# A change to a kernel

A Trainium2 kernel in raw Bass. Each change is traced through the code before it is run; then its result is given, and at the end why.

## The inputs

From the reference program:

~~~python
kernel_name = 'mk_macaron_d1_jaxref_r8_368061'
_drawn_inputs = setup_inputs
def setup_inputs(seed: int=0):
    np.random.seed(seed)
    _w = jnp.asarray
    def _L0_attn_setup():
        import jax, jax.numpy as jnp
        import numpy as np
        B, T, D = (8, 512, 128)
        def log_g(x):
            return jnp.where(x >= 0, jnp.log(jnp.maximum(x, 0) + 0.5), -jax.nn.softplus(-x))
        key = jax.random.key(seed)
        kx, kf, ki, kh = jax.random.split(key, 4)
        s = 1.0 / np.sqrt(D).astype(np.float32)
        return {'x': jax.random.normal(kx, (B, T, D), dtype=jnp.float32), 'Wf': jax.random.normal(kf, (D, D), dtype=jnp.float32) * s, 'Wi': jax.random.normal(ki, (D, D), dtype=jnp.float32) * s, 'Wh': jax.random.normal(kh, (D, D), dtype=jnp.float32) * s}
    _L0_attn_in = _L0_attn_setup()
    def _L0_ffn_setup():
        import jax, jax.numpy as jnp
        import numpy as np
        EPS = 1e-08
        def _ternary_linear(x, w):
            alpha = jnp.mean(jnp.abs(w))
            w_t = jnp.sign(w) * (jnp.abs(w) > 0.5 * alpha).astype(w.dtype)
            w_q = w + jax.lax.stop_gradient(w_t - w)
            d = x.shape[-1]
            rms = jnp.sqrt(jnp.sum(x * x, axis=-1, keepdims=True)) / jnp.sqrt(jnp.asarray(d, x.dtype))
            x_norm = x / (rms + EPS)
            return jnp.einsum('bsd,fd->bsf', x_norm, w_q)
        key = jax.random.key(seed)
        k1, k2, k3 = jax.random.split(key, 3)
        d_model, d_ff = (128, 512)
        B, S = (4, 512)
        x = jax.random.normal(k1, (B, S, d_model), dtype=jnp.float32)
        w_up = jax.random.normal(k2, (d_ff, d_model), dtype=jnp.float32) * 0.02
        w_down = jax.random.normal(k3, (d_model, d_ff), dtype=jnp.float32) * 0.02
        return {'x': x, 'w_up': w_up, 'w_down': w_down}
    _L0_ffn_in = _L0_ffn_setup()
    _d = {'L0_attn_x': _L0_attn_in['x'], 'L0_attn_Wf': _L0_attn_in['Wf'], 'L0_attn_Wi': _L0_attn_in['Wi'], 'L0_attn_Wh': _L0_attn_in['Wh'], 'L0_ffn_w_up': _L0_ffn_in['w_up'], 'L0_ffn_w_down': _L0_ffn_in['w_down']}
    _x0 = _d['L0_attn_x']
    _d['L0_attn_x'] = jax.random.normal(jax.random.fold_in(jax.random.key(seed), 1), (32, 256, 128), dtype=_x0.dtype)
    del _x0
    return _d
def setup_inputs(seed=0):
    import zlib
    import numpy as np
    out = dict(_drawn_inputs(seed))
    spreads = {}
    factors = {}
    for name, (base, spread) in spreads.items():
        noise = np.random.default_rng([zlib.crc32(name.encode()), seed]).standard_normal(out[name].shape)
        drawn = base * np.exp(spread * noise) if base else spread * noise
        out[name] = jnp.asarray(drawn.astype(out[name].dtype))
    for name, factor in factors.items():
        out[name] = (out[name] * factor).astype(out[name].dtype)
    return out
~~~

## The kernel

This version passes the check below. Parts that the changes do not touch are left out, as marked.

~~~python
from contextlib import ExitStack
import concourse.bass as bass
from concourse import mybir
F32 = mybir.dt.float32
F16 = mybir.dt.float16
BF16 = mybir.dt.bfloat16
ALU = mybir.AluOpType
ACT = mybir.ActivationFunctionType
AXIS = mybir.AxisListType
P = 128
TILES = 4
GT = TILES * P
LN_EPS = 1e-5
RMS_EPS = 1e-8
# ... lines 15 to 17 left out
BY_ACT = 4
HALF = P // 2
OFF_DIAGONAL = -float(2 ** 60)
def build_macaron(nc, x_in, w_f, w_i, w_h, w_up, w_down, x_out):
    batch, seq, d = x_in.shape
    dff = w_up.shape[0]
    chunks = dff // P
    tiles = batch * seq // P
    groups = tiles // TILES
    assert d == P and chunks == 4 and GT % seq == 0 and groups % 2 == 0
    x_src = x_in.rearrange("b s d -> (b s) d").rearrange("(n p) d -> p n d", p=P)
    x_dst = x_out.rearrange("b s d -> (b s) d").rearrange("(n p) d -> p n d", p=P)
    with ExitStack() as ctx:
        def sb(name, shape, dt=F32):
            return ctx.enter_context(nc.sbuf_tensor(name, shape, dt))
        def sem(name):
            return ctx.enter_context(nc.semaphore(name))
        X = sb("X", [P, tiles, d])
        ident = sb("ident", [P, P])
# ... lines 37 to 43 stand in the diff
        gate_raw = sb("gate_raw", [P, 3, d])
        below = sb("below", [P, dff])
        abs_junk = sb("abs_junk", [P, 2, dff])
        abs_sum = sb("abs_sum", [P, 2])
        limit = sb("limit", [P, 4])
        up_w = sb("up_w", [P, dff], F16)
        down_w = sb("down_w", [P, chunks, d], F16)
        down_w_half = sb("down_w_half", [P, chunks, d], F16)
        gate_w = sb("gate_w", [P, 3, d])
        st = sb("st", [P, 3, 2, TILES, 6])
        mv = [sb(f"mv{l}", [P, tiles, 3]) for l in range(3)]
        neg_mean = [sb(f"neg_mean{l}", [P, tiles]) for l in range(3)]
# ... lines 56 to 63 stand in the diff
        h_hi = sb("h_hi", [P, 2, chunks, GT], F16)
        h_lo = sb("h_lo", [P, 2, chunks, GT], F16)
        square_junk = sb("square_junk", [P, 2, TILES, P], BF16)
        ssq = sb("ssq", [P, 2, TILES])
        rms = sb("rms", [P, 2, TILES])
        rms_den = sb("rms_den", [P, 4, TILES])
        y_scale = sb("y_scale", [P, 4, TILES])
        xt = sb("xt", [P, 2, GT])
        sig_h = sb("sig_h", [P, 2, GT])
        sig_i = sb("sig_i", [P, 2, GT])
        cand = sb("cand", [P, 2, GT])
        inject = sb("inject", [P, 2, GT])
        hidden = sb("hidden", [P, 2, GT])
        T = ctx.enter_context(nc.psum_tensor("T", [P, GT], F32))
        G = ctx.enter_context(nc.psum_tensor("G", [P, TILES, P], F32))
        U01 = ctx.enter_context(nc.psum_tensor("U01", [P, 2, GT], F32))
        U23 = ctx.enter_context(nc.psum_tensor("U23", [P, 2, GT], F32))
        Y = ctx.enter_context(nc.psum_tensor("Y", [P, 2, TILES, d], F32))
        U = [U01, U23]
# ... lines 83 to 88 stand in the diff
            return T[:].rearrange("p (t e) -> p t e", e=P) if F == LAST else G
        def down_of(F):
            return U01[:, 0, :].rearrange("p (t d) -> p t d", d=d) if F == LAST else Y[:, F % 2]
        total = [G[:, 0, 0:1], U23[:, 1, 0:1]]
        x_loaded = [sem(f"x_loaded{g}") for g in range(groups)]
        x_stored = sem("x_stored")
        w_up_loaded, w_down_loaded, w_gate_loaded = sem("w_up_loaded"), sem("w_down_loaded"), sem("w_gate_loaded")
        consts_set, ident_zero = sem("consts_set"), sem("ident_zero")
        wsum_done, wtotal_done, limit_done = sem("wsum_done"), sem("wtotal_done"), sem("limit_done")
        mask_done = sem("mask_done")
        below_done, ternary_done = sem("below_done"), sem("ternary_done")
        w_turned, gate_taken = sem("w_turned"), sem("gate_taken")
        var_first, den_first, xn_first = sem("var_first"), sem("den_first"), sem("xn_first")
        stats_done = [sem(f"stats_done{l}") for l in range(3)]
        mv_done = [sem(f"mv_done{l}") for l in range(3)]
        var_set = [sem(f"var_set{l}") for l in range(3)]
        root_done = [sem(f"root_done{l}") for l in range(3)]
        den_done = [sem(f"den_done{l}") for l in range(3)]
        rstd_done = [sem(f"rstd_done{l}") for l in range(3)]
        shift_done = [None, sem("shift_done1"), sem("shift_done2")]
        xn_act_ready = sem("xn_act_ready")
        xn_ready, xt_ready, xt_taken, hi_ready = sem("xn_ready"), sem("xt_ready"), sem("xt_taken"), sem("hi_ready")
        up_ready, gelu_done = sem("up_ready"), sem("gelu_done")
        h_hi_done, h_lo_done, w_halved = sem("h_hi_done"), sem("h_lo_done"), sem("w_halved")
# ... lines 113 to 131 stand in the diff
        def _(sp):
            for g in range(groups):
                sp.dma_start(X[:, cols(g), :], x_src[:, cols(g), :]).then_inc(x_loaded[g], 16)
                if g == 1:
                    sp.dma_start(up_raw[:], w_up.rearrange("(c p) d -> p c d", p=P)).then_inc(w_up_loaded, 16)
                    sp.dma_start(down_raw[:], w_down).then_inc(w_down_loaded, 16)
                    for n, w in enumerate((w_h, w_i, w_f)):
                        sp.dma_start(gate_raw[:, n, :], w).then_inc(w_gate_loaded, 16)
            for g in range(groups - 2):
                sp.wait_ge(ffn_added, groups + g + 1)
                sp.dma_start(x_dst[:, cols(g), :], X[:, cols(g), :]).then_inc(x_stored, 16)
# ... lines 143 to 150 stand in the diff
            eng.memset(ident[:], 0.0).then_inc(ident_zero, 1)
            eng.memset(ones[:], 1.0).then_inc(consts_set, 1)
            eng.memset(half[:], 0.5).then_inc(consts_set, 1)
            eng.memset(minus_half[:], -0.5).then_inc(consts_set, 1)
            pool.wait_ge(ident_zero, 1)
            eng.affine_select(out=ident[:], in_=ident[:], compare_op=ALU.not_equal, fill=1.0, base=0,
                              pattern=[[-1, P]], channel_multiplier=1).then_inc(consts_set, 1)
            def gram_constants():
                eng.memset(ident16[:], 0.0).then_inc(ident_zero, 1)
                eng.memset(off_diag[:], OFF_DIAGONAL).then_inc(ident_zero, 1)
                pool.wait_ge(ident_zero, 3)
                eng.affine_select(out=ident16[:], in_=ident16[:], compare_op=ALU.not_equal, fill=1.0, base=0,
                                  pattern=[[-1, P]], channel_multiplier=1).then_inc(consts_set, 1)
                for n in range(2):
# ... lines 165 to 187 stand in the diff
                                  ALU.pow).then_inc(rstd_done[1], 1)
                pool.wait_ge(rstd_done[1], g + 1)
                eng.tensor_tensor(shift[1][:, cols(g)], neg_mean[1][:, cols(g)], rstd[1][:, cols(g)],
# ... lines 191 to 197 stand in the diff
                    c = g * TILES + t
                    m = eng.tensor_scalar(xn[:, n % 2, t, :], X[:, c, :], neg_mean[l][:, c:c + 1], rstd[l][:, c:c + 1],
                                          ALU.add, ALU.mult)
                m.then_inc(xn_ready, 1)
# ... lines 202 to 208 stand in the diff
            def inject_step(g):
                pool.wait_ge(cand_done, g + 1)
                pool.wait_ge(sig_done, 3 * g + 2)
                if g >= 2:
                    pool.wait_ge(scan_done, g - 1)
                eng.tensor_tensor(inject[:, g % 2, :], sig_i[:, g % 2, :], cand[:, g % 2, :], ALU.mult).then_inc(inject_done, 1)
            gram_constants()
            first_roots()
            ln_roots(0, 1)
            norm(1)
# ... lines 219 to 244 stand in the diff
            act.preload_act_table(ACT.Gelu)
            def weight_sum(n):
                act.wait_ge((w_up_loaded, w_down_loaded)[n], 16)
                eng.activation(abs_junk[:, n, :], down_raw[:] if n else up_raw[:].rearrange("p c d -> p (c d)"), ACT.Abs,
                               accum_out=abs_sum[:, n:n + 1]).then_inc(wsum_done, 1)
            def high_part(F):
# ... lines 251 to 254 left out
                eng.mul(xt_hi[:, F % 2, :], T[:], XN_SPLIT).then_inc(hi_ready, 1)
            def rnn_moments(g):
                act.wait_ge(mv_done[1], g + 1)
                if g >= 2:
                    act.wait_ge(rstd_done[1], g - 1)
                eng.activation(var_eps[:, g % 2, :], mv[1][:, cols(g), 1], ACT.Copy, bias=LN_EPS).then_inc(var_set[1], 1)
                eng.mul(neg_mean[1][:, cols(g)], mv[1][:, cols(g), 0], -1.0).then_inc(var_set[1], 1)
            def last_moments(g):
                act.wait_ge(mv_done[2], g + 1)
                eng.activation(mv[2][:, cols(g), 2], mv[2][:, cols(g), 1], ACT.Copy, bias=LN_EPS * RMS_EPS ** 2,
                               scale=RMS_EPS ** 2).then_inc(var_set[2], 1)
                eng.mul(neg_mean[2][:, cols(g)], mv[2][:, cols(g), 0], -1.0).then_inc(var_set[2], 1)
            def norm_tile(n, t):
# ... lines 268 to 271 left out
                eng.activation(xn[:, n % 2, t, :], X[:, c, :], ACT.Identity, bias=shift[l][:, c:c + 1],
                               scale=rstd[l][:, c:c + 1]).then_inc(xn_act_ready, 1)
            def gelu(F, part):
                act.wait_ge(up_ready, 2 * F + part + 1)
                eng.activation(U[part][:], U[part][:], ACT.Gelu, scale=1.0 / XN_SPLIT).then_inc(gelu_done, 1)
            def h_high(F, part):
                act.wait_ge(gelu_done, 2 * F + part + 1)
                if F >= 2:
                    act.wait_ge(down_done, F - 1)
                eng.mul(h_hi[:, F % 2, 2 * part:2 * part + 2, :], U[part][:], H_SPLIT).then_inc(h_hi_done, 1)
            def scale_rows(F):
                act.wait_ge(y_scale_done, F + 1)
                act.wait_ge(down_done, F + 1)
                for t in range(TILES):
                    m = eng.activation(scaled[:, t, :], down_of(F)[:, t, :], ACT.Identity, scale=y_scale[:, F % 4, t:t + 1])
                m.then_inc(scaled_done, 1)
            def gelu_chunk(c):
                if c == 0:
                    act.wait_ge(up_ready, 2 * LAST + 2)
                eng.activation(U[1][:, c, :], U[1][:, c, :], ACT.Gelu, scale=1.0 / XN_SPLIT).then_inc(gelu_done, 1)
            def h_high_chunk(c):
                act.wait_ge(gelu_done, 2 * LAST + 2 + c)
                eng.mul(h_hi[:, LAST % 2, 2 + c, :], U[1][:, c, :], H_SPLIT).then_inc(h_hi_done, 1)
            def copy_turned(g):
                act.wait_ge(xt_ready, groups + g + 1)
                if g >= 2:
                    act.wait_ge(gate_ready, 3 * (g - 1))
                eng.copy(xt[:, g % 2, :], T[:]).then_inc(xt_taken, 1)
            def gate(g, n):
# ... lines 301 to 308 stand in the diff
                elif n < 3 * groups:
                    high_part(n if n < groups else n - groups)
            def sum_squares(F):
                act.wait_ge(gram_done, F + 1)
                if F >= 2:
                    act.wait_ge(rms_ready, F - 1)
                for t in range(TILES):
                    m = eng.activation(square_junk[:, F % 2, t, 0:HALF], G[:, t, 0:HALF], ACT.Relu, accum_out=ssq[:, F % 2, t:t + 1])
                m.then_inc(ssq_done, 1)
            def ffn(F, n_next):
# ... lines 319 to 321 left out
                if F < LAST:
# ... lines 323 to 328 left out
                if F not in (0, groups) and not diagonal_by_max(F - 1):
                    sum_squares(F - 1)
            weight_sum(0)
            weight_sum(1)
            high_part(0)
            act.wait_ge(w_turned, 3)
# ... lines 335 to 341 stand in the diff
                turned(groups + r + 1)
                if by_both(groups + r + 2):
                    norm_tile(groups + r + 2, 2)
                gate(r, 0)
                gate(r, 1)
                if by_both(groups + r + 2):
                    norm_tile(groups + r + 2, 3)
# ... lines 349 to 354 stand in the diff
                    last_moments(r - 11)
            act.preload_act_table(ACT.Gelu)
            for k in range(groups):
                ffn(groups + k, 2 * groups + k + 1)
            scale_rows(LAST - 1)
            act.wait_ge(last_added, 2)
            eng.dma_start(x_dst[:, tiles - 2:tiles, :], X[:, tiles - 2:tiles, :]).then_inc(x_stored, 16)
        @block.tensor
        def _(pe):
# ... lines 364 to 371 left out
            def turn(n):
# ... lines 373 to 375 left out
                pe.wait_ge(xt_taken, n)
# ... lines 377 to 379 left out
            def up(F, part):
                n = F if F < groups else F + groups
                if part == 0:
                    pe.wait_ge(xt_taken, n + 1)
                if F == 0:
                    pe.wait_ge(ternary_done, 1)
                elif F == groups:
                    pe.wait_ge(sig_done, 3 * groups - 4 + 2 * part)
                    pe.wait_ge(cand_done, groups - 1 + part)
                    if part == 1:
                        pe.wait_ge(scan_done, groups - 1)
                else:
                    pe.wait_ge(h_lo_done, 2 * F + part - 1)
                for c in range(2):
                    f0 = (2 * part + c) * P
                    pe.matmul(U[part][:, c, :], up_w[:, f0:f0 + P], xt_hi[:, F % 2, :], start=True, stop=False)
# ... lines 396 to 427 stand in the diff
                    pe.wait_ge(w_halved, 1)
                if 2 <= F < LAST and 0 in rows:
                    pe.wait_ge(ffn_added, F - 1)
                for t in rows:
                    for c in range(chunks):
# ... lines 433 to 452 stand in the diff
                    pe.wait_ge(ssq_done, groups)
                else:
                    pe.wait_ge(rnn_added, g)
                for t in range(TILES):
                    m = pe.transpose(O[:, t, :], hidden[:, g % 2, t * P:(t + 1) * P], ident[:])
# ... lines 458 to 461 left out
            for c in range(chunks):
                m = pe.transpose(Y[:, 0, c, :], up_raw[:, c, :], ident[:])
            m.then_inc(w_turned, 1)
            pe.wait_ge(w_down_loaded, 16)
            for c in range(chunks):
                m = pe.transpose(Y[:, 1, c, :], down_raw[:, c * P:(c + 1) * P], ident[:])
# ... lines 468 to 479 left out
            for k in range(1, groups):
                up(k, 0)
                turn(k + 1)
                up(k, 1)
                gram(k - 1)
# ... lines 485 to 496 stand in the diff
            turn_back(groups - 1)
            for k in range(1, groups):
                if not up_within_down(groups + k - 1):
                    up(groups + k, 0)
                if k + 1 < groups:
                    turn(2 * groups + k + 1)
                up(groups + k, 1)
                gram(groups + k - 1)
                if up_within_down(groups + k):
# ... lines 506 to 515 stand in the diff
            def weight_limits(n):
                dve.wait_ge(wtotal_done, n + 1)
                for sign in range(2):
                    m = vec.tensor_scalar(limit[:, 2 * n + sign:2 * n + sign + 1], total[n],
                                          (0.5 if sign == 0 else -0.5) / (dff * d), None, ALU.mult)
                m.then_inc(limit_done, 1)
            def ternary_below(n):
# ... lines 523 to 526 left out
                vec.tensor_scalar(below[:], Y[:, n].rearrange("p t d -> p (t d)"), limit[:, 2 * n + 1:2 * n + 2], None,
                                  ALU.is_lt).then_inc(below_done, 1)
            def ternary(n):
                dve.wait_ge(below_done, n + 1)
                out = down_w[:].rearrange("p c d -> p (c d)") if n else up_w[:]
                vec.scalar_tensor_tensor(out=out, in0=Y[:, n].rearrange("p t d -> p (t d)"), scalar=limit[:, 2 * n:2 * n + 1],
                                         in1=below[:], op0=ALU.is_gt, op1=ALU.subtract).then_inc(ternary_done, 1)
            def stats(l, g):
                dve.wait_ge(x_loaded[g], 16)
                for t in range(TILES):
                    m = vec.bn_stats(st[:, l, g % 2, t, :], X[:, g * TILES + t, :])
                m.then_inc(stats_done[l], 1)
            def mean_var(l, g):
# ... lines 540 to 549 stand in the diff
                                  ALU.mult).then_inc(shift_done[2], 1)
            def first_variances():
                dve.wait_ge(mv_done[0], 1)
                vec.tensor_scalar(mv[0][:, cols(0), 2], mv[0][:, cols(0), 1], RMS_EPS ** 2, LN_EPS * RMS_EPS ** 2,
# ... lines 554 to 563 stand in the diff
                                      ALU.subtract, ALU.mult).then_inc(xn_first, 1)
            def low_part(F):
                dve.wait_ge(hi_ready, F + 1)
                vec.scalar_tensor_tensor(out=xt_lo[:, F % 2, :], in0=T[:], scalar=XN_SPLIT, in1=xt_hi[:, F % 2, :],
                                         op0=ALU.mult, op1=ALU.subtract).then_inc(xt_taken, 1)
            def h_low(F, part):
                dve.wait_ge(h_hi_done, 2 * F + part + 1)
                vec.scalar_tensor_tensor(out=h_lo[:, F % 2, 2 * part:2 * part + 2, :], in0=h_hi[:, F % 2, 2 * part:2 * part + 2, :],
                                         scalar=-1.0 / H_SPLIT, in1=U[part][:], op0=ALU.mult, op1=ALU.add).then_inc(h_lo_done, 1)
            def halve_down():
                dve.wait_ge(ternary_done, 2)
                vec.tensor_scalar(down_w_half[:], down_w[:], H_SPLIT, None, ALU.mult).then_inc(w_halved, 1)
            def h_low_chunk(c):
                dve.wait_ge(h_hi_done, 2 * LAST + 2 + c)
                vec.scalar_tensor_tensor(out=h_lo[:, LAST % 2, 2 + c, :], in0=h_hi[:, LAST % 2, 2 + c, :],
                                         scalar=-1.0 / H_SPLIT, in1=U[1][:, c, :], op0=ALU.mult, op1=ALU.add).then_inc(h_lo_done, 1)
            def sum_squares(F):
                dve.wait_ge(gram_done, F + 1)
                dve.wait_ge(rms_ready, F - 1)
                vec.tensor_reduce(ssq[:, F % 2, :], gram_of(F)[:, :, 0:HALF], AXIS.X, ALU.max).then_inc(ssq_done, 1)
            def scale_y(F):
                dve.wait_ge(rms_den_done, F + 1)
# ... lines 586 to 593 stand in the diff
                    if F == LAST and t % 2 == 1:
# ... lines 595 to 605 stand in the diff
                dve.wait_ge(sig_done, 3 * g + 3)
                if g >= 2:
# ... lines 608 to 614 stand in the diff
                dve.wait_ge(turned_back, g + 1)
                vec.tensor_tensor(X[:, cols(g), :], O[:], X[:, cols(g), :], ALU.add).then_inc(rnn_added, 1)
            later = [(l, g, t) for l in (1, 2) for g in range(groups) for t in range(TILES)]
            def later_stats(s):
                room = 0 if s < groups - 9 else 1 if s < groups - 5 else 4
                for _ in range(min(room, len(later))):
                    l, g, t = later.pop(0)
                    if t == 0:
                        dve.wait_ge(ffn_added if l == 1 else rnn_added, g + 1)
                    m = vec.bn_stats(st[:, l, g % 2, t, :], X[:, g * TILES + t, :])
                    if t == TILES - 1:
                        m.then_inc(stats_done[l], 1)
                        mean_var(l, g)
            def finish_ffn(k, q):
                for j, E in ((k - 2, k - 2), (q - 2, groups + q - 2)):
                    if 0 <= j < groups:
                        if E != LAST - 1:
                            scale_y(E)
                            if E == LAST - 2:
                                scale_y(E + 1)
                            add_ffn(E)
            stats(0, 0)
            mean_var(0, 0)
            first_variances()
            stats(0, 1)
            mean_var(0, 1)
# ... lines 641 to 644 left out
            scales(0, 1)
            low_part(0)
            stats(0, 2)
            mean_var(0, 2)
# ... lines 649 to 652 left out
            for k in range(2):
                low_part(k + 1)
                if k == 0:
                    scales(0, 2)
                h_low(k, 0)
                if k == 1:
                    scales(0, 3)
                stats(0, k + 3)
                mean_var(0, k + 3)
                h_low(k, 1)
            for s in range(2, 3 * groups + 2):
# ... lines 664 to 682 stand in the diff
                    if F + 1 not in (groups, 2 * groups):
                        low_part(F + 1)
                    h_low(F, 0)
                    if s == 2 * groups:
# ... lines 687 to 693 stand in the diff
                        sum_squares(F - 1)
# ... lines 695 to 707 stand in the diff
    from concourse.bass_utils import run_bass_kernel_spmd as run
    names = ["L0_attn_x", "L0_attn_Wf", "L0_attn_Wi", "L0_attn_Wh", "L0_ffn_w_up", "L0_ffn_w_down"]
    nc = bacc.Bacc("TRN2", target_bir_lowering=False, num_devices=1)
    arrays, args = {}, []
    for name in names:
# ... lines 713 to 718 left out
~~~

## The check

Each version is built for the chip and then run in the instruction-level simulator with its race detector on. The run must end, and the outputs must be finite and agree with the reference within bounds. A version can fail by a data race, a semaphore race, a deadlock, NaN or inf, wrong values, a read of memory that it has not written, or a refusal by the build. The simulator fills memory that was never written with NaN and refuses most reads of bytes that still belong to an earlier tile. The race detector takes semaphore waits and drains, with what follows from them, as order. Queue order serves between TensorE's matmuls and transposes, except in the row-tile case below; on another engine it does not order a compute instruction's write after an earlier compute instruction's read, whatever the distance. It also counts as data races, when nothing orders them, two engines on one PSUM bank and 32-partition quadrant, reads included; two matmuls from different row tiles of one tiling mode into one bank and quadrant; and two Pool instructions in which different Q7 cores both read or both write the same 16 partitions, the cores being counted from each operand's start partition. A wait on an engine's compute instruction covers its earlier compute instructions. Most reads of SBUF or PSUM bytes last written under another tensor's name are refused, padding included.

## Change 1, to the kernel above

~~~diff
--- before.py
+++ after.py
@@ -37,7 +37,7 @@
         ident16 = sb("ident16", [P, P], BF16)
         off_diag = sb("off_diag", [P, TILES, HALF], BF16)
         ones = sb("ones", [P, P])
-        half = sb("half", [P, TILES, 2])
+        half = sb("half", [P, 2 * TILES, 2])
         minus_half = sb("minus_half", [P, TILES])
         up_raw = sb("up_raw", [P, chunks, d])
         down_raw = sb("down_raw", [P, dff])
@@ -56,8 +56,8 @@
         shift = [None, sb("shift1", [P, tiles]), sb("shift2", [P, 2 * TILES])]
         rstd = [sb(f"rstd{l}", [P, tiles]) for l in range(3)]
         var_eps = sb("var_eps", [P, 2, TILES])
-        root = [sb(f"root{l}", [P, 2, TILES, 2]) for l in range(3)]
-        den = [sb(f"den{l}", [P, 2, TILES]) for l in range(3)]
+        root = [sb(f"root{l}", [P, 2, 2 * TILES, 2]) for l in range(3)]
+        den = [sb(f"den{l}", [P, 2, 2 * TILES]) for l in range(3)]
         xn = sb("xn", [P, 2, TILES, d])
         xt_hi = sb("xt_hi", [P, 2, GT], F16)
         xt_lo = sb("xt_lo", [P, 2, GT], F16)
@@ -83,6 +83,8 @@
         Z = [[U01[:, 0, :], U01[:, 1, :], U23[:, 0, :]],
              [U23[:, 1, :], Y[:, 0].rearrange("p t d -> p (t d)"), Y[:, 1].rearrange("p t d -> p (t d)")]]
         O = G
+        def z(g):
+            return [Z[1][0], Z[0][0], Z[1][1]] if g == 1 else Z[g % 2]
         LAST = 2 * groups - 1
         scaled = cand[:, 0, :].rearrange("p (t d) -> p t d", d=d)
         def gram_of(F):
@@ -113,19 +115,25 @@
         gram_done, ssq_done, rms_ready = sem("gram_done"), sem("ssq_done"), sem("rms_ready")
         rms_den_done, y_scale_done = sem("rms_den_done"), sem("y_scale_done")
         down_done, ffn_added, last_added = sem("down_done"), sem("ffn_added"), sem("last_added")
-        scaled_done, pool_added = sem("scaled_done"), sem("pool_added")
+        scaled_done, pool_added, rows_added = sem("scaled_done"), sem("pool_added"), sem("rows_added")
+        last_down = sem("last_down")
         gate_ready, sig_done, cand_done = sem("gate_ready"), sem("sig_done"), sem("cand_done")
         inject_done, scan_done = sem("inject_done"), sem("scan_done")
         turned_back, rnn_added = sem("turned_back"), sem("rnn_added")
         block = ctx.enter_context(nc.Block())
         def cols(g, n=TILES):
             return slice(g * TILES, g * TILES + n)
+        def links(l):
+            singles = 6 if l == 0 else groups
+            return [(l, g, 1) for g in range(singles)] + [(l, g, 2) for g in range(singles, groups, 2)]
+        def link_of(l, g):
+            return next(i for i, (_, first, n) in enumerate(links(l)) if first <= g < first + n)
         def by_both(n):
             return groups + 2 <= n < 2 * groups + 2
         def of_ffn(F):
             return F % groups
         def diagonal_by_max(F):
-            return F >= 2 * groups - 4
+            return F >= 2 * groups - 4 or F == groups - 2
         def up_within_down(F):
             return 2 * groups - 4 <= F < LAST
         @block.sync
@@ -143,8 +151,10 @@
             sp.wait_ge(last_added, 1)
             sp.dma_start(x_dst[:, tiles - 4:tiles - 2, :], X[:, tiles - 4:tiles - 2, :]).then_inc(x_stored, 16)
             sp.wait_ge(pool_added, 1)
-            sp.dma_start(x_dst[:, cols(groups - 2), :], X[:, cols(groups - 2), :]).then_inc(x_stored, 16)
-            sp.wait_ge(x_stored, 16 * (groups + 1))
+            sp.dma_start(x_dst[:, tiles - 8:tiles - 6, :], X[:, tiles - 8:tiles - 6, :]).then_inc(x_stored, 16)
+            sp.wait_ge(rows_added, 1)
+            sp.dma_start(x_dst[:, tiles - 6:tiles - 4, :], X[:, tiles - 6:tiles - 4, :]).then_inc(x_stored, 16)
+            sp.wait_ge(x_stored, 16 * (groups + 2))
         @block.gpsimd
         def _(pool):
             eng = nc.gpsimd
@@ -165,23 +175,26 @@
                     eng.affine_select(out=off_diag[:], in_=off_diag[:], compare_op=ALU.not_equal, fill=0.0, base=-n * HALF,
                                       pattern=[[0, TILES], [-1, HALF]], channel_multiplier=1).then_inc(mask_done, 1)
                     pool.wait_ge(mask_done, n + 1)
-            def ln_moments(l, g):
-                pool.wait_ge(mv_done[l], g + 1)
-                eng.tensor_scalar(mv[l][:, cols(g), 2], mv[l][:, cols(g), 1], RMS_EPS ** 2, LN_EPS * RMS_EPS ** 2,
-                                  ALU.mult, ALU.add).then_inc(var_set[l], 1)
-                eng.tensor_scalar(neg_mean[l][:, cols(g)], mv[l][:, cols(g), 0], -1.0, 1.0,
+            def ln_moments(i, l, first, n):
+                pool.wait_ge(mv_done[l], i + 1)
+                eng.tensor_scalar(mv[l][:, cols(first, n * TILES), 2], mv[l][:, cols(first, n * TILES), 1], RMS_EPS ** 2,
+                                  LN_EPS * RMS_EPS ** 2, ALU.mult, ALU.add).then_inc(var_set[l], 1)
+                eng.tensor_scalar(neg_mean[l][:, cols(first, n * TILES)], mv[l][:, cols(first, n * TILES), 0], -1.0, 1.0,
                                   ALU.mult, ALU.mult).then_inc(var_set[l], 1)
-            def ln_roots(l, g):
-                if l == 0 or g >= BY_ACT:
-                    ln_moments(l, g)
-                pool.wait_ge(var_set[l], 2 * (g if l == 0 else g + 1))
-                eng.tensor_tensor(root[l][:, g % 2], mv[l][:, cols(g), 1:3], half[:], ALU.pow).then_inc(root_done[l], 1)
-                pool.wait_ge(root_done[l], g + 1)
-                eng.tensor_tensor(den[l][:, g % 2], root[l][:, g % 2, :, 0], root[l][:, g % 2, :, 1],
+            def ln_roots(l, i):
+                _, first, n = links(l)[i]
+                w = n * TILES
+                if l == 0 or i >= BY_ACT:
+                    ln_moments(i, l, first, n)
+                pool.wait_ge(var_set[l], 2 * (i if l == 0 else i + 1))
+                eng.tensor_tensor(root[l][:, i % 2, 0:w, :], mv[l][:, cols(first, w), 1:3], half[:, 0:w, :],
+                                  ALU.pow).then_inc(root_done[l], 1)
+                pool.wait_ge(root_done[l], i + 1)
+                eng.tensor_tensor(den[l][:, i % 2, 0:w], root[l][:, i % 2, 0:w, 0], root[l][:, i % 2, 0:w, 1],
                                   ALU.add).then_inc(den_done[l], 1)
             def first_roots():
                 pool.wait_ge(var_first, 1)
-                eng.tensor_tensor(root[0][:, 0], mv[0][:, cols(0), 1:3], half[:], ALU.pow).then_inc(root_done[0], 1)
+                eng.tensor_tensor(root[0][:, 0, 0:TILES, :], mv[0][:, cols(0), 1:3], half[:, 0:TILES, :], ALU.pow).then_inc(root_done[0], 1)
             def rnn_scales(g):
                 pool.wait_ge(var_set[1], 2 * (g + 1))
                 eng.tensor_tensor(rstd[1][:, cols(g)], var_eps[:, g % 2, :], minus_half[:],
@@ -191,7 +204,7 @@
                                   ALU.mult).then_inc(shift_done[1], 1)
             def norm(n):
                 l, g = divmod(n, groups)
-                pool.wait_ge(rstd_done[l], g + 1)
+                pool.wait_ge(rstd_done[l], link_of(l, g) + 1)
                 if n >= 2:
                     pool.wait_ge(xt_ready, n - 1)
                 for t in range(POOL_TILES if by_both(n) else TILES):
@@ -202,7 +215,7 @@
             def rms_step(F):
                 par = F % 2
                 pool.wait_ge(ssq_done, F + 1)
-                eng.tensor_tensor(rms[:, par, :], ssq[:, par, :], half[:, :, 0], ALU.pow).then_inc(rms_ready, 1)
+                eng.tensor_tensor(rms[:, par, :], ssq[:, par, :], half[:, 0:TILES, 0], ALU.pow).then_inc(rms_ready, 1)
                 pool.wait_ge(rms_ready, F + 1)
                 eng.tensor_scalar(rms_den[:, F % 4, :], rms[:, par, :], 2.0 / dff ** 0.5, 2.0 * H_SPLIT * RMS_EPS,
                                   ALU.mult, ALU.add).then_inc(rms_den_done, 1)
@@ -219,26 +232,28 @@
             ln_roots(0, 2)
             for s in range(0, 3 * groups):
                 k, r, q = s, s - groups, s - 2 * groups
-                if 0 <= k - 2 < groups - 1:
+                if 0 <= k - 2 < groups - 2:
                     rms_step(k - 2)
                 if 0 <= q - 2 < groups:
                     rms_step(q - 2 + groups)
                 if s + 2 < 3 * groups:
                     norm(s + 2)
+                if s == groups:
+                    rms_step(groups - 2)
                 if 0 <= r < groups:
                     inject_step(r)
                 if s == groups:
                     rms_step(groups - 1)
                 if 0 <= s - 12 < groups:
                     rnn_scales(s - 12)
-                if k + 3 < groups:
-                    ln_roots(0, k + 3)
+                if k + 3 < groups and (k < 3 or k % 2 == 1):
+                    ln_roots(0, link_of(0, k + 3))
                 if 0 <= s - 28 < groups:
                     ln_roots(2, s - 28)
             rms_step(2 * groups - 2)
             rms_step(2 * groups - 1)
             pool.wait_ge(scaled_done, 1)
-            eng.tensor_tensor(X[:, cols(groups - 2), :], X[:, cols(groups - 2), :], scaled, ALU.add).then_inc(pool_added, 1)
+            eng.tensor_tensor(X[:, tiles - 8:tiles - 6, :], X[:, tiles - 8:tiles - 6, :], scaled[:, 0:2, :], ALU.add).then_inc(pool_added, 1)
         @block.scalar
         def _(act):
             eng = nc.scalar
@@ -301,8 +316,8 @@
                 act.wait_ge(gate_ready, 3 * g + n + 1)
                 if n == 1 and g >= 2:
                     act.wait_ge(inject_done, g - 1)
-                out = (sig_h[:, g % 2, :], sig_i[:, g % 2, :], Z[g % 2][2])[n]
-                eng.activation(out, Z[g % 2][n], ACT.Sigmoid).then_inc(sig_done, 1)
+                out = (sig_h[:, g % 2, :], sig_i[:, g % 2, :], z(g)[2])[n]
+                eng.activation(out, z(g)[n], ACT.Sigmoid).then_inc(sig_done, 1)
             def turned(n):
                 if groups <= n < 2 * groups:
                     copy_turned(n - groups)
@@ -335,7 +350,7 @@
             eng.copy(gate_w[:], G[:, 0:3, :]).then_inc(gate_taken, 1)
             for k in range(groups):
                 ffn(k, k + 1)
-                if k >= 11:
+                if 11 <= k < groups - 1:
                     rnn_moments(k - 11)
             act.preload_act_table(ACT.Sigmoid)
             for r in range(groups):
@@ -349,6 +364,7 @@
                 gate(r, 2)
                 if r == 0:
                     sum_squares(groups - 1)
+                    rnn_moments(4)
                 if r + 5 < groups:
                     rnn_moments(r + 5)
                 elif r - 11 < BY_ACT:
@@ -396,32 +412,39 @@
                     m = pe.matmul(U[part][:, c, :], up_w[:, f0:f0 + P], xt_lo[:, F % 2, :], start=False, stop=True)
                 m.then_inc(up_ready, 1)
             def gram(F):
-                par = F % 2
-                pe.wait_ge(h_lo_done, 2 * F + 2 if F < LAST else 2 * F + 1)
-                D = gram_of(F)
+                pe.wait_ge(h_lo_done, 2 * F + 2)
                 if F == 0:
                     pe.wait_ge(consts_set, 5)
                     pe.wait_ge(mask_done, 2)
                     pe.wait_ge(gate_taken, 1)
                 elif F == groups:
                     pe.wait_ge(rnn_added, groups)
-                if 1 <= F < LAST:
+                if F >= 1:
                     pe.wait_ge(ssq_done, F)
+                mask(F)
+                for t in range(TILES):
+                    for c in range(chunks):
+                        m = products(F, t, c, t == TILES - 1 and c == chunks - 1)
+                m.then_inc(gram_done, 1)
+            def mask(F):
                 for n in range(2):
-                    pe.matmul(D[n * HALF:(n + 1) * HALF, :, 0:HALF], ident16[:, n * HALF:(n + 1) * HALF], off_diag[:],
+                    pe.matmul(gram_of(F)[n * HALF:(n + 1) * HALF, :, 0:HALF], ident16[:, n * HALF:(n + 1) * HALF], off_diag[:],
                               start=True, stop=False, tile_position=(0, n * HALF))
-                order = [(t, c) for t in range(TILES) for c in range(chunks)]
-                if F == LAST:
-                    order.sort(key=lambda tc: tc[1])
-                for i, (t, c) in enumerate(order):
-                    if F == LAST and t == 0 and c >= 2:
-                        pe.wait_ge(h_lo_done, 2 * F + c)
-                    for right in (h_hi, h_lo):
-                        for n in range(2):
-                            e = slice(t * P + n * HALF, t * P + (n + 1) * HALF)
-                            m = pe.matmul(D[n * HALF:(n + 1) * HALF, t, 0:HALF], h_hi[:, par, c, e], right[:, par, c, e],
-                                          start=False, stop=i == len(order) - 1 and right is h_lo, tile_position=(0, n * HALF))
-                m.then_inc(gram_done, 1)
+            def products(F, t, c, last):
+                for right in (h_hi, h_lo):
+                    for n in range(2):
+                        e = slice(t * P + n * HALF, t * P + (n + 1) * HALF)
+                        m = pe.matmul(gram_of(F)[n * HALF:(n + 1) * HALF, t, 0:HALF], h_hi[:, F % 2, c, e], right[:, F % 2, c, e],
+                                      start=False, stop=last and right is h_lo, tile_position=(0, n * HALF))
+                return m
+            def last_gram(c):
+                pe.wait_ge(h_lo_done, 2 * LAST + max(c, 1))
+                if c == 0:
+                    mask(LAST)
+                for t in range(TILES):
+                    m = products(LAST, t, c, t == TILES - 1 and c == chunks - 1)
+                if c == chunks - 1:
+                    m.then_inc(gram_done, 1)
             def down(F, rows=range(TILES)):
                 par = F % 2
                 if F == 0:
@@ -433,20 +456,28 @@
                         for part, w in ((h_hi, down_w), (h_lo, down_w_half)):
                             m = pe.matmul(down_of(F)[:, t, :], part[:, par, c, t * P:(t + 1) * P], w[:, c, :],
                                           start=(c == 0 and part is h_hi), stop=(c == chunks - 1 and part is h_lo))
-                if TILES - 1 in rows:
+                    if F == LAST:
+                        m.then_inc(last_down, 1)
+                if TILES - 1 in rows and F < LAST:
                     m.then_inc(down_done, 1)
-            def gates(g):
-                pe.wait_ge(xt_taken, groups + g + 1)
-                if g >= 2:
+            def gate(g, n):
+                if n == 0:
+                    pe.wait_ge(xt_taken, groups + g + 1)
+                if g == 0:
+                    pe.wait_ge(h_lo_done, 2 * groups - 1 if n < 2 else 2 * groups)
+                elif g == 1 and n == 0:
+                    pe.wait_ge(h_lo_done, 2 * groups)
+                elif g == 1 and n == 1:
+                    pe.wait_ge(cand_done, 1)
+                elif g == 1:
+                    pe.wait_ge(ffn_added, groups - 1)
+                elif n == 0:
                     pe.wait_ge(cand_done, g - 1)
-                    pe.wait_ge(sig_done, 3 * (g - 1))
+                    pe.wait_ge(sig_done, 3 * (g - 1) if g > 2 else 5)
                     pe.wait_ge(scan_done, g - 1)
-                elif g == 0:
-                    pe.wait_ge(h_lo_done, 2 * groups)
-                for n in range(3):
-                    if g == 1 and n >= 1:
-                        pe.wait_ge(ffn_added, groups - 2 + n)
-                    pe.matmul(Z[g % 2][n], gate_w[:, n, :], xt[:, g % 2, :], start=True, stop=True).then_inc(gate_ready, 1)
+                if g == 3 and n == 2:
+                    pe.wait_ge(ffn_added, groups)
+                pe.matmul(z(g)[n], gate_w[:, n, :], xt[:, g % 2, :], start=True, stop=True).then_inc(gate_ready, 1)
             def turn_back(g):
                 pe.wait_ge(scan_done, g + 1)
                 if g == 0:
@@ -485,12 +516,17 @@
                 down(k - 1)
             for r in range(groups):
                 turn(groups + r + 1)
-                gates(r)
+                if r != 1:
+                    for n in range(3):
+                        gate(r, n)
                 if r >= 1:
                     turn_back(r - 1)
                 if r == 0:
+                    gate(1, 0)
                     gram(groups - 1)
+                    gate(1, 1)
                     down(groups - 1)
+                    gate(1, 2)
             up(groups, 0)
             turn(2 * groups + 1)
             up(groups, 1)
@@ -506,10 +542,16 @@
                     down(groups + k - 1, range(0, 2))
                     up(groups + k + 1, 0)
                     down(groups + k - 1, range(2, TILES))
-                else:
+                elif k < groups - 1:
                     down(groups + k - 1)
-            gram(2 * groups - 1)
-            down(2 * groups - 1)
+            down(LAST - 1, [0])
+            last_gram(0)
+            last_gram(1)
+            last_gram(2)
+            down(LAST - 1, [1])
+            last_gram(3)
+            down(LAST - 1, [2, 3])
+            down(LAST)
         @block.vector
         def _(dve):
             vec = nc.vector
@@ -540,10 +582,13 @@
                 dve.wait_ge(stats_done[l], g + 1)
                 for t in range(TILES):
                     m = vec.bn_aggr(mv[l][:, g * TILES + t, 0:2], st[:, l, g % 2, t, :])
-                m.then_inc(mv_done[l], 1)
-            def scales(l, g):
-                dve.wait_ge(den_done[l], g if l == 0 else g + 1)
-                vec.reciprocal(rstd[l][:, cols(g)], den[l][:, g % 2]).then_inc(rstd_done[l], 1)
+                _, first, n = links(l)[link_of(l, g)]
+                if g == first + n - 1:
+                    m.then_inc(mv_done[l], 1)
+            def scales(l, i):
+                _, first, n = links(l)[i]
+                dve.wait_ge(den_done[l], i if l == 0 else i + 1)
+                vec.reciprocal(rstd[l][:, cols(first, n * TILES)], den[l][:, i % 2, 0:n * TILES]).then_inc(rstd_done[l], 1)
             def shift_last(g):
                 dve.wait_ge(rstd_done[2], g + 1)
                 vec.tensor_tensor(shift[2][:, cols(g)], neg_mean[2][:, cols(g)], rstd[2][:, cols(g)],
@@ -554,10 +599,10 @@
                                   ALU.mult, ALU.add).then_inc(var_first, 1)
             def first_norm():
                 dve.wait_ge(root_done[0], 1)
-                vec.tensor_tensor(den[0][:, 0], root[0][:, 0, :, 0], root[0][:, 0, :, 1],
+                vec.tensor_tensor(den[0][:, 0, 0:TILES], root[0][:, 0, 0:TILES, 0], root[0][:, 0, 0:TILES, 1],
                                   ALU.add).then_inc(den_first, 1)
                 dve.wait_ge(den_first, 1)
-                vec.reciprocal(rstd[0][:, cols(0)], den[0][:, 0]).then_inc(rstd_done[0], 1)
+                vec.reciprocal(rstd[0][:, cols(0)], den[0][:, 0, 0:TILES]).then_inc(rstd_done[0], 1)
                 dve.wait_ge(rstd_done[0], 1)
                 for t in range(TILES):
                     vec.tensor_scalar(xn[:, 0, t, :], X[:, t, :], mv[0][:, t, 0:1], rstd[0][:, t:t + 1],
@@ -586,8 +631,11 @@
                 vec.reciprocal(y_scale[:, F % 4, :], rms_den[:, F % 4, :]).then_inc(y_scale_done, 1)
             def add_ffn(F):
                 dve.wait_ge(y_scale_done, F + 1)
-                dve.wait_ge(down_done, F + 1)
-                for t in range(TILES):
+                if F < LAST:
+                    dve.wait_ge(down_done, F + 1)
+                for t in range(TILES):
+                    if F == LAST:
+                        dve.wait_ge(last_down, t + 1)
                     xt_ = X[:, of_ffn(F) * TILES + t, :]
                     m = vec.scalar_tensor_tensor(out=xt_, in0=down_of(F)[:, t, :], scalar=y_scale[:, F % 4, t:t + 1], in1=xt_,
                                                  op0=ALU.mult, op1=ALU.add)
@@ -595,11 +643,15 @@
                         m.then_inc(last_added, 1)
                 if F < LAST:
                     m.then_inc(ffn_added, 1)
+            def add_scaled_rows():
+                dve.wait_ge(scaled_done, 1)
+                vec.tensor_tensor(X[:, tiles - 6:tiles - 4, :], scaled[:, 2:4, :], X[:, tiles - 6:tiles - 4, :],
+                                  ALU.add).then_inc(rows_added, 1)
             def candidate(g):
                 dve.wait_ge(sig_done, 3 * g + 1)
                 if g >= 2:
                     dve.wait_ge(inject_done, g - 1)
-                vec.scalar_tensor_tensor(out=cand[:, g % 2, :], in0=Z[g % 2][0], scalar=0.5, in1=sig_h[:, g % 2, :],
+                vec.scalar_tensor_tensor(out=cand[:, g % 2, :], in0=z(g)[0], scalar=0.5, in1=sig_h[:, g % 2, :],
                                          op0=ALU.add, op1=ALU.max).then_inc(cand_done, 1)
             def scan(g):
                 dve.wait_ge(inject_done, g + 1)
@@ -608,7 +660,7 @@
                     dve.wait_ge(turned_back, g - 1)
                 for b in range(GT // seq):
                     part = slice(b * seq, (b + 1) * seq)
-                    m = vec.tensor_tensor_scan(hidden[:, g % 2, part], Z[g % 2][2][:, part], inject[:, g % 2, part],
+                    m = vec.tensor_tensor_scan(hidden[:, g % 2, part], z(g)[2][:, part], inject[:, g % 2, part],
                                                0.5, ALU.mult, ALU.add)
                 m.then_inc(scan_done, 1)
             def add_rnn(g):
@@ -664,19 +716,18 @@
                 k, r, q = s, s - groups, s - 2 * groups
                 F = k if k < groups else groups + q
                 in_ffn = 0 <= k < groups or 0 <= q < groups
-                if k + 3 < groups:
-                    stats(0, k + 3)
-                    mean_var(0, k + 3)
-                if k + 2 < groups:
-                    scales(0, k + 2)
+                for g in ([5, 6] if k == 2 else [k + 4]):
+                    if g < groups:
+                        stats(0, g)
+                        mean_var(0, g)
+                if k + 2 < groups and (k < 4 or k % 2 == 0):
+                    scales(0, link_of(0, k + 2))
                 if s > 2 * groups and 0 <= s - 29 < groups:
                     scales(2, s - 29)
                 if r == groups - 1:
                     low_part(groups)
                 if 0 <= r - 1 < groups:
                     scan(r - 1)
-                if not in_ffn:
-                    finish_ffn(k, q)
                 if 0 <= r < groups:
                     candidate(r)
                 if in_ffn:
@@ -687,7 +738,7 @@
                         scales(2, s - 29)
                     if F < LAST:
                         h_low(F, 1)
-                        if F >= 1 and diagonal_by_max(F - 1):
+                        if diagonal_by_max(F - 1):
                             sum_squares(F - 1)
                     else:
                         h_low_chunk(0)
@@ -695,13 +746,19 @@
                         h_low_chunk(1)
                         sum_squares(F)
                     finish_ffn(k, q)
-                later_stats(s)
+                if s != 2 * groups:
+                    later_stats(s)
                 if 0 <= r - 1 < groups:
                     add_rnn(r - 1)
+                if s == 2 * groups:
+                    later_stats(s)
+                if not in_ffn:
+                    finish_ffn(k, q)
                 if 29 <= s < 2 * groups:
                     scales(2, s - 29)
                 if 29 <= s < 31:
                     shift_last(s - 29)
+            add_scaled_rows()
 def kernel(**inputs):
     import numpy as np
     import concourse.bacc as bacc
~~~

### Trace

1. Hunks in order.
- `half` doubles; `root`, `den` hold 2*TILES entries.
- `z(g)` remaps group 1's gate outputs onto U23[1], U01[0], Y[0].
- New semaphores `rows_added`, `last_down`; `links`, `link_of`; `diagonal_by_max` gains F = 14.
- SP: the store of group 14 is split; the final count is `groups + 2`.
- Pool: `ln_moments`, `ln_roots` go by link; `rms_step(14)` moves after `norm(18)`; the final add covers two tiles.
- ACT: `z(g)`; `rnn_moments(4)` moves to r = 0.
- PE: `gram` splits into `mask`, `products`, `last_gram`; `down(LAST)` increments `last_down` per row; `gates` becomes `gate(g, n)`; the tail interleaves `down(LAST - 1)` with `last_gram`.
- DVE: `mean_var`, `scales` by link; `add_ffn(LAST)` waits per row; `add_scaled_rows`; `finish_ffn` moves to the step's end outside the FFN phases.

2. Sizes: batch*seq = 8192 rows, tiles = 64, groups = 16, LAST = 31. U01, U23 and Y each hold two 512-fp32 slices, so each slice is a 2 KiB bank; T and G are one bank each. That fills eight banks.

3. Do the link counts agree? `links(0)` gives 0..5 single, then first groups 6, 8, 10, 12, 14 as links 6..10. Pool issues links 1, 2, then 3, 4, 5 at s = 0, 1, 2, then 6..10 at s = 3, 5, 7, 9, 11. DVE issues scales 1, 2, 3, then 4, 5 at s = 2, 3, and 6..10 at s = 4, 6, 8, 10, 12. `den_done[0]` reaches i after link i because link 0 uses `den_first`. Link 6 needs `mv_done[0]` 7, posted at DVE s = 3 by group 7; link 7 needs group 9, posted at s = 5. Pool's `norm(6)` at s = 4 waits for `rstd_done[0]` 7, which DVE supplies at s = 4. No cycle appears.

4. Reuse of `den`: link 6 writes slot 0 at Pool s = 3. The reader `scales(0, 4)` posts `rstd_done[0]` 5, and `norm(4)` at s = 2 waited for it. Link 8 follows `norm(6)`, which waited for 7. `st` slot 0 for group 6 is written after `mean_var(0, 5)` waited on `stats_done[0]` 6, an instruction later than `mean_var(0, 4)`. These are ordered.

5. F = 14 by maximum. DVE `sum_squares(14)` at s = 15 waits for `gram_done` 15 and `rms_ready` 13; ACT skips it in `ffn(15)`. Could `ssq_done` be met by the other engine's increment? `gram(15)` waits for `ssq_done` 15, and ACT's `sum_squares(15)` waits for `gram_done` 16, so the increments are serial.

6. Gate banks. `gate(0, 0)` and `gate(0, 1)` write U01 after `h_lo_done` 31, the last read of U01 by F = 15. `gate(0, 2)` and `gate(1, 0)` wait for 32. `gate(1, 1)` overwrites U01[0]: `cand_done` 1 covers candidate(0), which itself waited for `sig_done` 1. `gate(1, 2)` overwrites Y[0] after `ffn_added` 15, the end of `add_ffn(14)`. `gate(2, 0)` rewrites U01[0]; its `sig_done` 5 covers the sigmoid of `gate(1, 1)`. `gate(3, 1)` uses Y[0] after `scan_done` 2, and `gate(3, 2)` uses Y[1] after `ffn_added` 16. All close.

7. Is there a deadlock around s = 16? DVE does candidate(0), `later_stats`, then `finish_ffn`, which needs `rms_den_done` 15. Pool does `norm(18)` (`rstd_done[1]` 3, `xt_ready` 17), then `rms_step(14)`, then `inject_step(0)`. PE reaches `gate(1, 0)` once `copy_turned(1)` has run, then gram(15), `down(15)`, and `gate(1, 2)` after `add_ffn(14)`. At s = 17 DVE's `add_rnn(0)` needs `turn_back(0)`, behind `turn(18)`; nothing there needs `add_ffn(15)`. `rnn_moments(4)` comes after `sum_squares(15)`, and Pool's `rnn_scales(4)` comes after `rms_step(15)`. No cycle.

8. Tail on PE: after `gram(30)` come `down(LAST - 1, [0])`, `last_gram(0)` to `last_gram(2)`, row 1, `last_gram(3)`, rows 2 and 3, then `down(LAST)`. `last_gram` waits are 63, 63, 64, 65, matching `h_low(31, 0)` and the two chunks. `mask(LAST)` starts each half of T once, and the products accumulate into it; the starts of `down(LAST - 1)` go to Y[0], another bank. The `ffn_added` 29 wait is met by `add_ffn(28)` at s = 46. `down_done` 31 is posted with row 3.

9. `down(LAST)` writes `U01[:, 0, :]`, four rows of 128 columns in one bank, over all 128 partitions. Its only signal is, inside the row loop, `if F == LAST: m.then_inc(last_down, 1)`. The reader does `dve.wait_ge(last_down, t + 1)` and then reads `down_of(F)[:, t, :]`. For t = 0 DVE waits for 1, so row 0's matmuls are finished, but rows 1, 2 and 3 are not covered. Those matmuls write the same bank and the same four quadrants that DVE is reading.

10. Does anything else order them? Before `add_ffn(31)`, DVE waits for `y_scale_done` 32, which follows from `rms_den_done` 32, `ssq_done` 32 and `gram_done` 32. That last one is posted by `last_gram(3)`, ahead of `down(LAST)` in the PE queue. `add_ffn(29)` waits for `down_done` 30, and the scaled rows rest on `down_done` 31; both precede `down(LAST)`. PE makes no wait on DVE between its rows. So row 0's read and row 1's matmuls are unordered; t = 1 against rows 2, 3 and t = 2 against row 3 are the same. The Trainium skill's PSUM page states that a TensorE write and a VectorE read of one bank and quadrant collide even on disjoint columns, and says to guard by bank and quadrant, not by address.

11. The removed wait was `down_done` 32, which covered every row before the first read. That the Pool chain may take longer than the remaining matmuls is timing, and no semaphore carries it.

12. Remaining places. `add_scaled_rows` adds tiles 58 and 59 and Pool adds 56 and 57, disjoint, each after `scaled_done`. Stores: 14 + 1 + 1 + 1 from SP and 1 from ACT make 18 = `groups + 2`. `half[:, 0:w, :]` matches the operand shapes and is memset whole.

13. Weighing: the counts, the remapped gates and the tail order hold. The fault met first is the per-row `last_down` handshake inside a single bank, U01[0], which leaves DVE reads and PE writes unordered. A detector that takes semaphore waits as order should report a PSUM bank data race; values would otherwise probably agree. The remaining doubt is that the chain of root and reciprocal steps may hide the overlap in time.

Verdict before the run: it fails with a data race (chance of passing: 14 in 100).

### Result

The version failed with a data race.

~~~text
PsumBankConflict: PSUM bank conflict (core 0): DVE READ(U01) and the earlier PE WRITE(U01) both use PSUM bank 2, partitions 0-31, and nothing orders them: the earlier instruction is PE instruction #3709 and engine DVE is only synchronized with PE instructions through #3685.
Prior Instruction I-5849 :  PE Matmult out=[dt.float32@U01_set+384:[[1024, 128], [1, 128]]] in=[dt.float16@down_w_half_set+384:[[512, 128], [1, 128]], dt.float16@h_lo_set+3968:[[4096, 128], [1, 128]]] start_tensor_calc=False stop_tensor_calc=True tile_size=(128, 128) tile_position=(0, 0)  update:S[last_down]++1
Current Instruction I-7029 : DVE TensorScalarPtr wait:S[last_down]>=1 out=[dt.float32@X_set+7680:[[8192, 128], [1, 128]]] in=[dt.float32@U01_set:[[1024, 128], [1, 128]], dt.float32@y_scale_set+12:[[16, 128], [1, 1]], dt.float32@X_set+7680:[[8192, 128], [1, 128]]] op0=AluOpType.mult reverse0=False op1=AluOpType.add reverse1=False apply_transpose=False is_tensor_scalar_addr=False is_scalar_tensor_tensor=True is_tensor_tensor_scan=False negate_second_output=False 
~~~

## Trying a fix

Steps 9 and 10 found this: PE #3709, the row 3 matmul at U01+384 that posts `last_down`, is unordered against DVE's row 0 read at U01, which waits only for 1. The repair must give each separately signalled row its own bank.

~~~diff
--- before.py
+++ after.py
@@ -90,6 +90,6 @@
         def gram_of(F):
             return T[:].rearrange("p (t e) -> p t e", e=P) if F == LAST else G
-        def down_of(F):
-            return U01[:, 0, :].rearrange("p (t d) -> p t d", d=d) if F == LAST else Y[:, F % 2]
+        def down_row(F, t):
+            return U[t // 2][:, t % 2, 0:d] if F == LAST else Y[:, F % 2, t, :]
         total = [G[:, 0, 0:1], U23[:, 1, 0:1]]
         x_loaded = [sem(f"x_loaded{g}") for g in range(groups)]
@@ -299,5 +299,5 @@
                 act.wait_ge(down_done, F + 1)
                 for t in range(TILES):
-                    m = eng.activation(scaled[:, t, :], down_of(F)[:, t, :], ACT.Identity, scale=y_scale[:, F % 4, t:t + 1])
+                    m = eng.activation(scaled[:, t, :], down_row(F, t), ACT.Identity, scale=y_scale[:, F % 4, t:t + 1])
                 m.then_inc(scaled_done, 1)
             def gelu_chunk(c):
@@ -455,5 +455,5 @@
                     for c in range(chunks):
                         for part, w in ((h_hi, down_w), (h_lo, down_w_half)):
-                            m = pe.matmul(down_of(F)[:, t, :], part[:, par, c, t * P:(t + 1) * P], w[:, c, :],
+                            m = pe.matmul(down_row(F, t), part[:, par, c, t * P:(t + 1) * P], w[:, c, :],
                                           start=(c == 0 and part is h_hi), stop=(c == chunks - 1 and part is h_lo))
                     if F == LAST:
@@ -638,5 +638,5 @@
                         dve.wait_ge(last_down, t + 1)
                     xt_ = X[:, of_ffn(F) * TILES + t, :]
-                    m = vec.scalar_tensor_tensor(out=xt_, in0=down_of(F)[:, t, :], scalar=y_scale[:, F % 4, t:t + 1], in1=xt_,
+                    m = vec.scalar_tensor_tensor(out=xt_, in0=down_row(F, t), scalar=y_scale[:, F % 4, t:t + 1], in1=xt_,
                                                  op0=ALU.mult, op1=ALU.add)
                     if F == LAST and t % 2 == 1:
~~~

Rows 0 to 3 of `down(LAST)` now fill U01[0], U01[1], U23[0] and U23[1], so `last_down` t + 1 covers all matmuls in the bank being read. The new risk is overwriting U23 early, but `last_gram(3)` first waits for `h_lo_done` 65, after the last chunk read. No PSUM is added and no count changes. A left-out use of `down_of`, or a later fault in the tail, remains possible but unlikely. Chance of passing: 88 in 100.

The patched version passed the check.

The run confirms that four banks, one for each row of `down(LAST)`, satisfy the checker; it does not show how a chip behaves, since the patched version was not run on one. The patch cures the fault, keeps the per-row waits and gives up nothing of the change. "The repair must give each separately signalled row its own bank" is too strong: waiting for `last_down` 4 before the first read would also order the pair. The printed code shows no other place to mend.

## Why change 1 failed

The deciding rule is the Trainium skill's PSUM page's, enforced by the check: order two engines by bank and quadrant, not by address. Before the change, `dve.wait_ge(down_done, F + 1)` put every row's matmuls ahead of the first read. The page measures wrong read data and status 1004 even on disjoint columns, so an overlap would be an error on a chip too; whether timing produces it here was not run.

The trace in hindsight. The forecast before the run was right. Step 9 decided it, with the exact pair of lines, and step 10 showed that the `gram_done` chain ends before `down(LAST)`. The message's #3685 agrees: each row is 8 matmuls, so it lies 24 before #3709 and ends row 0. The recounts hold: waits 63, 63, 64, 65 in step 8, links 6 to 10 in steps 3 and 4, 18 stores in step 12.

Step 5 leans partly on `ffn`, and step 7 on `turn`, whose bodies are partly left out. The result settles step 13's doubt about time hiding the overlap: the checker asked for order. The patched version has the same links, gate remapping and `last_gram`, and it passed, so those closings held there.

To carry over. When a PSUM wait is narrowed from a whole output to one row, check that every TensorE write to that bank and quadrant that could run during the read is ordered against it, not just those of the row that is read.
